# A change to a kernel

A Trainium2 kernel in raw Bass. Each change is traced through the code before it is run; then its result is given, and at the end why.

## The inputs

The reference program's inputs, by name, type and shape:

~~~text
L0_attn_x: float32 [8, 512, 512]
L0_attn_qkv_w: float32 [1536, 512]
L0_attn_qkv_norm_w: float32 [512]
L0_attn_proj_w: float32 [512, 512]
L0_attn_proj_norm_w: float32 [512]
L0_attn_norm_w: float32 [512]
L0_attn_s: float32 [16]
L0_ffn_W1: float32 [2048, 512]
L0_ffn_W2: float32 [512, 2048]
L0_ffn_W3: float32 [2048, 512]
~~~

## The kernel

This version passes the check below. Parts that the changes do not touch are left out, as marked.

~~~python
from contextlib import ExitStack
import numpy as np
import concourse.bass as bass
from concourse import mybir
ALU = mybir.AluOpType
ACT = mybir.ActivationFunctionType
AX = mybir.AxisListType
F32 = mybir.dt.float32
F16 = mybir.dt.float16
I32 = mybir.dt.int32
P = 128
EXPONENT = 0x7F800000
LN_EPS = 1e-5
RMS_EPS = float(np.finfo(np.float32).eps)
OUT_NORM_EPS = 1e-6
TINY = 1e-30
X_SCALE = 2.0 ** 11
W_SCALE = 2.0 ** 15
PRE_SCALE = 2.0 ** 14
QKV_SCALE = 2.0 ** 6
SCORE_SCALE = 2.0 ** -20
STATE_SCALE = 2.0 ** -23
def macaron_kernel(nc, x, qkv_w, qkv_norm_w, proj_w, proj_norm_w, norm_w, s, w1, w2, w3, out):
    B, T, D = x.shape
    H = w1.shape[0]
    HEADS = s.shape[0]
    HD = D // HEADS
    TT = T // P
    KT = D // P
    HT = H // P
    HG = P // HD
    GROUPS = HEADS // HG
    QKV_T = 3 * D // P
    PROJ_T = D // P
    QK_SCALE = float(HD) ** -0.5
    STAGES = 4
    FOURTHS = 4
    BUTTERFLIES = HT.bit_length() - 2
    CHUNKS = 4
    TERNS = 4
    assert (D, T, HG, QKV_T, PROJ_T, HT) == (512, 512, 4, 12, 4, 16)
    HID_SCALE = W_SCALE / D / 4
    FAST = 3
    PAIRS = HT // 2
    HALF = T // 2
    COMBOS = 7
    OUTS = 7
    ctx = ExitStack()
    with ctx:
        def sb(name, shape, dt=F32):
            return ctx.enter_context(nc.sbuf_tensor(name, shape, dt))
        def sem(name):
            return ctx.enter_context(nc.semaphore(name))
        w1t = sb("w1t", [P, 2, KT, H], F16)
        w3t = sb("w3t", [P, 2, KT, H], F16)
        w2t = sb("w2t", [P, HT, 2, D], F16)
        wqkv = sb("wqkv", [P, KT, 3 * D], F16)
        mask = sb("mask", [P, HEADS, P])
        xin = sb("xin", [P, TT, D])
        xt_whole = sb("xt", [P, KT * T])
        xt = xt_whole[:].bitcast(F16).rearrange("p (s a k t) -> p s a k t", s=2, a=2, k=KT)
        zt = sb("zt", [P, 2, KT, T], F16)
        cent = sb("cent", [P, 3, D])
        centred = cent[:, 0]
        halves = cent[:, 1:3].bitcast(F16).rearrange("p b (a d) -> p b a d", a=2)
        tern = cent[:].rearrange("p b d -> p (b d)").bitcast(F16).rearrange("p (r d) -> p r d", d=D)
        sizes = dict(x1=TT * D, hid=2 * D, gate=D, hfull=D, x2=TT * D, yt=KT * T, qs=HG * T // 2, ks=HG * T // 2,
                     kdec=(TT - 1) * P, flow=T, sc=2 * HG * P, state=(TT - 1) * HD, state_parts=(TT - 1) * HD,
                     states=HG * (TT - 1) * HD // 2)
        early_use = sizes["x1"] + sizes["hid"] + sizes["gate"] + sizes["hfull"] + KT * H + 2 * T
        late = dict(hid_f32=8 * P, streamed=2 * 3 * HALF, u_sums=2 * HALF)
        tail = dict(lam_t=GROUPS * P, junk=T, ident=P, hadamard=P, kept=2 * T)
        late_from = sum(sizes.values())
        work = sb("work", [P, max(late_from + sum(late.values()), early_use + sum(tail.values()))])
        at, offsets, start = {}, {}, 0
        for name, n in sizes.items():
            offsets[name] = start
            at[name] = work[:, start:start + n]
            start += n
        start = late_from
        for name, n in late.items():
            at[name] = work[:, start:start + n]
            start += n
        start = early_use
        for name, n in tail.items():
            at[name] = work[:, start:start + n]
            start += n
        x1 = at["x1"].rearrange("p (t d) -> p t d", t=TT)
        x2 = at["x2"].rearrange("p (t d) -> p t d", t=TT)
        yt = at["yt"].bitcast(F16).rearrange("p (s a k t) -> p s a k t", s=2, a=2, k=KT)
        hid = at["hid"].bitcast(F16).rearrange("p (b a t) -> p b a t", b=2, a=2)
        gate, hfull, flow = at["gate"], at["hfull"], at["flow"]
        plain_area = work[:, offsets["hid"]:offsets["hid"] + sizes["hid"] + sizes["gate"] + sizes["hfull"]]
        n_combos = 2 * COMBOS * P
        combos = plain_area[:, 0:n_combos].bitcast(F16).rearrange("p (b a i t) -> p b a i t", b=2, a=2, i=COMBOS)
        hid_f32 = at["hid_f32"].rearrange("p (i t) -> p i t", i=8)
        w2_sums = at["hid_f32"].rearrange("p (i d) -> p i d", i=4)
        streamed = at["streamed"].bitcast(F16).rearrange("p (b a i d) -> p b a i d", b=2, a=2, i=3)
        u_sums = at["u_sums"].rearrange("p (b d) -> p b d", b=2)
        junk = at["junk"]
        BLOCKS = 3
        qs = at["qs"].bitcast(F16).rearrange("p (h t) -> p h t", h=HG)
        ks = at["ks"].bitcast(F16).rearrange("p (h t) -> p h t", h=HG)
        wproj = at["qs"].bitcast(F16).rearrange("p (k d) -> p k d", k=KT)
        kdec = at["kdec"].bitcast(F16).rearrange("p (a e) -> p a e", a=2)
        sc = at["sc"].bitcast(F16).rearrange("p (b a h t) -> p b a h t", b=2, a=2, h=HG)
        q_parts = sb("q_parts", [P, 2, T], F16)
        k_parts = sb("k_parts", [P, 2, T], F16)
        k_turned_parts = sb("k_turned_parts", [P, 2, TT, P], F16)
        kT = sb("kT", [P, T])
        parts_dram = nc.dram_tensor("parts_dram", [2, 2, P, 2, T], F16, kind="Internal").ap()
        x1_dram = nc.dram_tensor("x1_dram", [B, P, TT, D], F32, kind="Internal").ap()
        x2_dram = nc.dram_tensor("x2_dram", [B, P, TT, D], F32, kind="Internal").ap()
        hid_dram = nc.dram_tensor("hid_dram", [HT, P, 2, T], F16, kind="Internal").ap()
        wproj_dram = nc.dram_tensor("wproj_dram", [P, KT, D], F16, kind="Internal").ap()
        w2_dram = nc.dram_tensor("w2_dram", [PAIRS, P, 2, 3, HALF], F16, kind="Internal").ap()
        norm_dram = nc.dram_tensor("norm_dram", [B, TT, P, 2 * D], F16, kind="Internal").ap()
        def rows_of(f):
            if f.n == 2 * B - 1:
                return x1
            whole = at["yt"] if f.x is yt else xt_whole[:]
            return whole.rearrange("p (t d) -> p t d", t=TT)
        def values(buffer):
            return buffer.rearrange("p t d -> p (t d)").bitcast(F16).rearrange("p (t g a e) -> p t g a e", t=TT, g=GROUPS, a=2)
        state = at["state"].rearrange("p (c e) -> p c e", c=TT - 1)
        state_parts = at["state_parts"].bitcast(F16).rearrange("p (a c e) -> p a c e", a=2, c=TT - 1)
        states = at["states"].bitcast(F16).rearrange("p (h c e) -> p h c e", h=HG, c=TT - 1)
        state_dram = nc.dram_tensor("state_dram", [2, P, 2, TT - 1, HD], F16, kind="Internal").ap()
        first = sizes["x1"] + sizes["hid"] + sizes["gate"] + sizes["hfull"]
        w2n = work[:, first:first + KT * H].rearrange("p (t h) -> p t h", t=KT)
        wst = work[:, first:first + 16 * D].rearrange("p (r d) -> p r d", r=16)
        early = w2t[:].rearrange("p j a d -> p (j a d)").bitcast(F32)
        n_stage = STAGES * 2 * D
        stage = early[:, 0:n_stage].rearrange("p (b m d) -> p b m d", b=STAGES, m=2)
        x_next = mask[:].rearrange("p h t -> p (h t)").rearrange("p (t d) -> p t d", t=TT)
        qst = x_next
        w2f = [xt_whole[:]] + [w2n[:, t, :] for t in range(KT - 1)]
        w_parts = [q_parts[:], k_parts[:]] + [v.bitcast(F16).rearrange("p (a d) -> p a d", a=2)
                                              for v in (kT[:], at["lam_t"])]
        keep = ([wqkv[:].rearrange("p k d -> p (k d)")[:, 2 * T * i:2 * T * (i + 1)] for i in range(6)]
                + [at["kept"].bitcast(F16)[:, 2 * T * i:2 * T * (i + 1)] for i in range(2)]
                + [at["x1"].bitcast(F16)[:, 2 * T * i:2 * T * (i + 1)] for i in range(4)]
                + [work[:, first + KT * H + T * i:first + KT * H + T * (i + 1)].bitcast(F16) for i in range(2)])
        w2_parts = [v.bitcast(F16).rearrange("p (j a d) -> p j a d", a=2, d=P)
                    for v in (kT[:], at["lam_t"], cent[:, 1], cent[:, 2])]
        first_hid = [v.rearrange("p (a t) -> p a t", a=2) for v in keep] + [hid[:, 0], hid[:, 1]]
        spill = [q_parts[:], k_parts[:]]
        f16_pair = [v.bitcast(F16).rearrange("p (a t) -> p a t", a=2) for v in (gate, hfull, kT[:])]
        second_hid = ([f16_pair[0], f16_pair[1], q_parts[:], k_parts[:], f16_pair[2]] + first_hid[12:16]
                      + [f16_pair[0], f16_pair[1]] + first_hid[12:16] + [f16_pair[0]])
        ident = at["ident"]
        hadamard = at["hadamard"].bitcast(F16).rearrange("p (b j) -> p b j", b=2)
        bits_p, bits_j = cent[:, 1, 0:P].bitcast(I32), cent[:, 1, P:2 * P].bitcast(I32)
        hadamard_f32 = cent[:, 0, 0:P]
        first_cent = zt[:].rearrange("p a k t -> p (a k t)").bitcast(F32).rearrange("p (t d) -> p t d", t=TT)
        lam_rev = sb("lam_rev", [P, TT - 1, HEADS])
        lam_out = sb("lam_out", [P, TT - 1, HEADS])
        lift, lower = sb("lift", [P, HEADS]), sb("lower", [P, HEADS])
        lower_col = sb("lower_col", [P, GROUPS])
        lam_T = sb("lam_T", [P, GROUPS])
        qnw_row = sb("qnw_row", [P, D])
        nw_row = sb("nw_row", [P, D])
        pw_row = sb("pw_row", [P, D])
        s_row = sb("s_row", [P, HEADS])
        s_col = sb("s_col", [P, GROUPS])
        small = k_turned_parts[:].rearrange("p a c e -> p (a c e)").bitcast(F32)
        rows = small[:, 0:64].rearrange("p (i j m) -> p i j m", i=2, j=HT)
        row_ss = small[:, 64:96].rearrange("p (j m) -> p j m", j=HT)
        row_sc = small[:, 96:128].rearrange("p (j m) -> p j m", j=HT)
        g_scale = sb("g_scale", [P, HT])
        l_scale = sb("l_scale", [P, HT])
        f2 = sb("f2", [P, HT])
        ss2 = sb("ss2", [P, KT, 4])
        tops = sb("tops", [P, 2])
        top_all = sb("top_all", [P, 2])
        ones2, top_pair = cent[0:2, 0, 0:P], cent[0:2, 0, P:P + 2]
        half = sb("half", [P, 4])
        w2_scale = sb("w2_scale", [P, 1])
        asum, asum_all = small[:, 128:144], small[:, 144:160]
        tiny = sb("tiny", [P, 16])
        ffn_unscale = sb("ffn_unscale", [P, 1])
        o_scale = sb("o_scale", [P, 1])
        proj_scale = sb("proj_scale", [P, 1])
# ... lines 184 to 192 left out
        def bank(name):
            return ctx.enter_context(nc.psum_tensor(name, [P, 512], F32))
# ... lines 195 to 201 left out
        g_ready, l_ready, d_ready = sem("g_ready"), sem("l_ready"), sem("d_ready")
        d_step = sem("d_step")
        gate_ready, hfull_ready = sem("gate_ready"), sem("hfull_ready")
# ... lines 205 to 221 left out
        hid_back = [sem(f"hid_back{j}") for j in range(HT)]
        flipped2 = [sem("flipped2_even"), sem("flipped2_odd")]
        x1_back = [sem(f"x1_back{t}") for t in range(TT)]
        k_turned, kd_f32, kd_hi, kd_lo = sem("k_turned"), sem("kd_f32"), sem("kd_hi"), sem("kd_lo")
# ... lines 226 to 249 left out
        ORDER = [("ffn1", 0), ("ffn1", 1), ("ffn1", 2), ("ffn1", 3), ("ffn2", 0), ("ffn1", 4), ("ffn2", 1), ("ffn2", 2),
                 ("ffn1", 5), ("ffn2", 3), ("ffn1", 6), ("ffn2", 4), ("ffn1", 7), ("ffn2", 5), ("ffn2", 6), ("ffn2", 7)]
        PER = 3 * HT
        def add(slots, at, steps):
            slots.setdefault(at, []).extend(steps)
        def feed_forward(n, slots):
            base = PER * (n - 2)
            which, batch = ORDER[n]
            finish = [("resid", t) for t in range(TT)]
            steps = [("begin", n)]
            for j in range(HT):
# ... lines 261 to 272 left out
                steps += slots.get(base + 3 * j + 2, [])
                if n == FAST - 1 and j >= 2 and j % 2 == 0:
                    steps += [("w2sums", j // 2 - 1)]
            if n == FAST - 1:
                steps += [("w2sums", PAIRS - 1)]
            return steps + ([("back", (batch, 0)), ("back", (batch, 1))] if which == "ffn2" else [])
        def fast_feed_forward(n, slots):
            base = PER * (n - 2)
            which, batch = ORDER[n]
            last = n == 2 * B - 1
            steps = [("begin", n)]
            for s_half in range(2):
                for p in range(PAIRS):
                    slot = base + (HT + PAIRS) * s_half + 3 * p
                    steps += [("hgate", (s_half, p)), ("w2stream", PAIRS * s_half + p)] + slots.get(slot, []) + [("hlin", (s_half, p))]
                    if which == "ffn2" and not last and p == PAIRS - 1:
                        steps += [("back", (batch, s_half))]
                    if n == FAST and s_half == 0 and p == 0:
                        steps += [("begin", n - 1), ("down", HT - 1)] + [("resid", t) for t in range(TT)] + [("begin", n)]
                    steps += [("hlow", (s_half, p, 0))] + slots.get(slot + 1, []) + [("hlow", (s_half, p, 1))]
# ... lines 293 to 296 left out
                    elif s_half:
                        steps += [("hdown", (0, PAIRS - 1)), ("hout", 0), ("resid", 0), ("resid", 1)] + slots.get(slot + 2, [])
                    elif n > FAST:
                        steps += [("begin", n - 1), ("hdown", (1, PAIRS - 1)), ("hout", 1), ("resid", 2), ("resid", 3), ("begin", n)]
                        steps += slots.get(slot + 2, [])
# ... lines 302 to 306 left out
        def norm_steps(key):
            return ([[("stat", key)], [("prep", (key, 0))]]
                    + [[("split", (key, t - 1)), ("prep", (key, t))] for t in range(1, TT)] + [[("split", (key, TT - 1))]])
        def attention_slots():
            slots, taken = {}, {}
            def norm(at, key):
                if key[0] in ("ffn1", "qkv"):
                    for t in range(TT):
                        add(slots, at - 2 + t // 2, [("rows", (key, t))])
                for i, steps in enumerate(norm_steps(key)):
                    assert at + i not in taken, (key, at + i, taken[at + i])
                    taken[at + i] = key
                    add(slots, at + i, steps)
            for b in range(B):
# ... lines 321 to 352 left out
                for t in range(TT):
                    add(slots, out_norm - 5 + t if b < B - 1 else end + 10 + t, [("rows", (("ffn2", b), t))])
                norm(out_norm, ("ffn2", b))
            add(slots, 4, [("early", 3)])
            for at, n in LATE_STORES.items():
# ... lines 358 to 364 left out
        FIRST_NORM, PERIOD, GROUP_PERIOD = -13, 78, 12
        LATE_STORES = {3: 1, 103: 3, 150: 4, 195: 5, 339: 8, 483: 11}
        SCALED = [slice(j, j + 1) for j in range(4)] + [slice(j, j + 2) for j in range(4, HT, 2)]
        def chunks_in(j):
            return 16 if j == 0 else 32 * (j // STAGES) + (16 if j % STAGES == 0 else 32)
        def gained(j):
            return 1 + next(n for n, js in enumerate(SCALED) if j < js.stop)
        def scaled(j, m):
            return gained(j) + (1 if j else m)
# ... lines 374 to 451 left out
        CHUNK_ORDER = (0, 2, 1, 3)
        SAME_HOME = {9: 0, 10: 1, 11: 5, 12: 6, 13: 7, 14: 8, 15: 9}
        SLOTS = attention_slots()
        STEPS = first_steps(SLOTS)
        for n in range(2, FAST):
            STEPS += feed_forward(n, SLOTS)
        for n in range(FAST, 2 * B):
            STEPS += fast_feed_forward(n, SLOTS)
        def bank_use(step, arg):
            if step == "v":
                return arg[1] % 2, 2
            if step in ("turn", "proj"):
                return arg[1] % 2, 1
            if step == "pv":
                return 1, 1
            return {"q": (0, 2), "k": (0, 2), "score": (0, 1), "kv": (1, 1)}.get(step)
# ... lines 468 to 485 left out
        def filled(step, arg):
            return USES[step, arg]
        def squares_before(t, scaled):
            return max(2 * t - 1, 0) if not scaled else 2 * t + (2 if t < TT - 1 else 1)
        def copied(step, arg, b):
            return COPIED[step, arg][b]
        def operand_of(n):
            return zt if n == 1 else yt if n % 2 else xt
        def token_tile(operand, t):
            if operand is zt:
                return zt[:, :, :, P * t:P * (t + 1)]
            return operand[:, t // 2, :, :, P * (t % 2):P * (t % 2 + 1)]
        def all_tokens(operand, part, k):
            return zt[:, part, k, :] if operand is zt else operand[:, :, part, k, :]
        def tiles_before(n):
            return HT * min(n, FAST) + 2 * HT * max(n - FAST, 0)
        def steps_before(n):
            return (HT - 1) * min(n, FAST) + 2 * (PAIRS - 1) * max(n - FAST, 0)
        def downs_before(n):
            return TT * min(n, FAST) + 2 * TT * max(n - FAST, 0)
        def pairs_before(n, s_half, p):
            return PAIRS * (2 * (n - FAST) + s_half) + p
        def halves_before(n, s_half):
            return 2 * (n - FAST) + s_half
        def wait_for_pair(engine, q):
            h, p = divmod(q, PAIRS)
            if p == PAIRS - 1:
                engine.wait_ge(d_ready, downs_before(FAST) + TT * (h + 1))
            else:
                engine.wait_ge(d_step, steps_before(FAST) + (PAIRS - 1) * h + p + 1)
        class FeedForward:
            def __init__(self, n):
                self.n, (self.which, self.batch), self.x = n, ORDER[n], operand_of(n)
        def norm_source(key):
            kind, b = key
            if kind == "ffn1":
                return {1: x_next, 2: x_next, 3: x1}.get(b, xin)
            return x1 if kind == "qkv" else x2
        def flips(key, t):
            return 16 * (2 * (NORM[key] - 1) + t // 2 + 1)
        def outputs_before(n):
            return sum(1 for which, _ in ORDER[:n] if which == "ffn2")
        def halves_of(n, t):
            return [slice(0, D // 2), slice(D // 2, D)] if n == 2 * B - 1 and t == TT - 1 else [slice(0, D)]
        def tokens_out(f):
            return (xin, x1) if f.which == "ffn1" else (rows_of(f), rows_of(f))
        def wait_for_rows(engine, f, s_half):
            if f.which == "ffn1":
                engine.wait_ge(x_loaded, 16 * f.batch)
                engine.wait_ge(x1_stored, 16 * f.batch)
            else:
                engine.wait_ge(x2_back[s_half], 16 * (f.batch + 1))
        def hidden(n, j):
            return first_hid[j] if n == 0 else hid[:, j % 2]
        block = ctx.enter_context(nc.Block())
        @block.sync
        def _(sp):
            def load_chunk(j):
                for m, mat in enumerate((w1, w3)):
                    sp.dma_start(stage[:, j % STAGES, m, :], mat[P * j:P * (j + 1), :]).then_inc(w_loaded[j % STAGES], 16)
            def quarter(q):
                src = qkv_w[q * D:(q + 1) * D, :] if q < 3 else proj_w
                return src.rearrange("(c p) d -> p c d", p=P)
            def load_quarter(q):
                for half in range(2):
                    rows_h = slice(2 * half, 2 * half + 2)
                    if q:
                        sp.wait_ge(q_sum, 2 * q - 1 + half)
                    sp.dma_start(qst[:, rows_h, :], quarter(q)[:, rows_h, :]).then_inc(qst_loaded[half], 16)
            def load_w2(t, half):
                cols = slice(half * H // 2, (half + 1) * H // 2)
                sp.dma_start(w2n[:, t, cols], w2[P * t:P * (t + 1), cols]).then_inc(w2_loaded[t], 16)
# ... lines 558 to 564 left out
            def operand_free(n):
                if n >= 4:
                    sp.wait_ge(l_ready, tiles_before(n - 1))
                    if ORDER[n - 2][0] == "ffn2":
                        sp.wait_ge(y_stored, 16 * outputs_before(n - 1))
            for step, arg in STEPS:
# ... lines 571 to 618 left out
                elif step == "reload":
# ... lines 620 to 630 left out
                    sp.dma_start(second_hid[j], hid_dram[j]).then_inc(hid_back[j], 16)
                elif step == "resid" and f.batch == B - 1 and f.which == "ffn2":
                    for i, cols in enumerate(halves_of(n, arg)):
                        if arg % 2:
# ... lines 635 to 638 left out
                elif step == "store" or (step == "resid" and arg == TT - 1 and n not in LATE_STORES.values()):
                    done = FeedForward(arg) if step == "store" else f
                    sp.wait_ge(res_done, TT * (done.n + 1))
                    if done.which == "ffn2":
                        sp.dma_start(out_tiles[bass.ds(done.batch * TT, TT)].rearrange("t p d -> p t d"), rows_of(done)
                                     ).then_inc(y_stored, 16)
# ... lines 645 to 661 left out
                elif step == "back":
                    batch, s_half = arg
                    if n < 2 * B - 1:
                        sp.wait_ge(l_ready, tiles_before(n) + (HT * (s_half + 1) if n >= FAST else HT))
                    sp.wait_ge(x2_stored, 16 * (batch + 1))
                    two = slice(2 * s_half, 2 * s_half + 2)
# ... lines 668 to 743 left out
                elif step == "split":
                    key, t = arg
                    sp.wait_ge(ln_lo, TT * (NORM[key] - 1) + (t + 1))
                    turned = halves[:, t % 2].rearrange("p a d -> p (a d)")
                    if key[0] == "ffn2":
                        sp.dma_start(norm_dram[key[1], t], turned).then_inc(flipped[t % 2], 16)
                    else:
# ... lines 751 to 760 left out
                elif step == "unpark":
                    batch, t = arg
                    sp.wait_ge(flipped[t % 2], flips(("ffn2", batch), t))
                    target = operand_of(ORDER.index(("ffn2", batch)))
                    operand_free(ORDER.index(("ffn2", batch)))
                    sp.dma_start_transpose(token_tile(target, t).rearrange("p a k t -> p (a k) t"), norm_dram[batch, t]
                                           ).then_inc(flipped2[batch % 2], 16)
            sp.wait_ge(y_stored, 16 * (B - 1 + TT + 1))
        @block.gpsimd
        def _(pool):
            chain = [0]
            def link(ins):
                chain[0] += 1
                ins.then_inc(pool_chain, 1)
                pool.wait_ge(pool_chain, chain[0])
# ... lines 776 to 782 left out
            for step, arg in STEPS:
# ... lines 784 to 816 left out
                elif step == "w2sums":
                    p = arg
                    pool.wait_ge(d_step, steps_before(FAST - 1) + p + 1)
                    pool.wait_ge(w2_final_lo, HT)
                    if p:
# ... lines 822 to 857 left out
        def _(act):
# ... lines 859 to 864 left out
            def sum_squares(v, out, done):
                if squares:
                    act.wait_ge(*squares[-1])
                nc.scalar.activation(junk, v, ACT.Square, accum_out=out).then_inc(done, 1)
                squares.append((done, 1 + sum(1 for d, _ in squares if d is done)))
            def square_sum(a, t, scaled):
                i = squares_before(t, scaled)
                if scaled:
                    act.wait_ge(o_scaled, TT * a + t + 1)
                if i >= 2:
                    act.wait_ge(o_stats, 2 * TT * a + i - 1)
                sums = o_squares[:, TT * scaled + t:TT * scaled + t + 1]
                nc.scalar.activation(squares_out[:, i % 2], x2[:, t, :], ACT.Square, accum_out=sums).then_inc(o_stats, 1)
            for step, arg in STEPS:
# ... lines 879 to 972 left out
                elif step == "hgate":
                    s_half, p = arg
                    done = tiles_before(n) + HT * s_half + 2 * p
                    act.wait_ge(g_ready, done + 2)
                    if n == FAST and s_half + p == 0:
                        act.wait_ge(w2_sum_lo, 2 * PAIRS)
                    for e, tile in enumerate((p, p + PAIRS)):
                        act.wait_ge(lo_ready, done if n == FAST and s_half + p == 0 else done - 1 + e)
                        nc.scalar.activation(hid_f32[:, 2 * e:2 * e + 2].rearrange("p i t -> p (i t)"),
                                             g_bank[:, HALF * e:HALF * (e + 1)], ACT.Silu,
                                             scale=g_scale[:, tile:tile + 1]).then_inc(gate_ready, 1)
                elif step == "hlin":
# ... lines 985 to 988 left out
                    else:
                        act.wait_ge(d_ready, downs_before(FAST))
                    nc.scalar.copy(combos[:, q % 2, 0, 0:COMBOS:COMBOS - 1], hid_f32[:, 1:8:6]).then_inc(hi_ready, 1)
                    act.wait_ge(hid_sums, 3 * q + 3)
                    nc.scalar.copy(combos[:, q % 2, 0, 1:COMBOS - 1], hid_f32[:, 2:7]).then_inc(hi_ready, 1)
                elif step == "hout":
                    h = halves_before(n, arg)
                    act.wait_ge(d_ready, downs_before(FAST) + 4 * h + 1)
                    if h:
                        act.wait_ge(rows_added, h)
# ... lines 999 to 1034 left out
                elif step == "v":
# ... lines 1036 to 1038 left out
                    if t == 0 and batch:
                        act.wait_ge(x2_stored, 16 * batch)
                        act.wait_ge(ln_norm, TT * (NORM["ffn2", batch - 1] + 1))
                    nc.scalar.mul(values(x2)[:, t, :, 0, :],
                                  a_bank[b][:].rearrange("p (g e) -> p g e", g=GROUPS), QKV_SCALE / X_SCALE).then_inc(a_free[b], 1)
# ... lines 1044 to 1079 left out
        def _(dve):
            chain = [0]
            def link(ins):
                chain[0] += 1
                ins.then_inc(dve_chain, 1)
                dve.wait_ge(dve_chain, chain[0])
            def power(out, in_, flip):
                if flip:
                    return nc.vector.tensor_scalar(out.bitcast(I32), in_.bitcast(I32), EXPONENT, EXPONENT,
                                                   ALU.bitwise_and, ALU.bitwise_xor)
                return nc.vector.tensor_scalar(out.bitcast(I32), in_.bitcast(I32), EXPONENT, None, ALU.bitwise_and)
            def inverse_norm(out, ss, doublings=0):
                link(nc.vector.tensor_scalar(out.bitcast(I32), ss.bitcast(I32), 24, None, ALU.logical_shift_right))
                return nc.vector.tensor_scalar(out.bitcast(I32), out.bitcast(I32), -float(1 << 23), float(189 + doublings << 23),
                                               ALU.mult, ALU.add)
            dve.wait_ge(pool_const, 2)
            for step, arg in STEPS:
# ... lines 1097 to 1257 left out
                elif step == "low":
# ... lines 1259 to 1261 left out
                    nc.vector.tensor_tensor(parts[:, 1, :], hfull, parts[:, 0, :], ALU.subtract).then_inc(lo_ready, 1)
                elif step == "resid" and n < FAST:
                    t = arg
                    dve.wait_ge(d_ready, n * TT + (t + 1))
# ... lines 1266 to 1304 left out
                elif step == "hout":
                    s_half, h = arg, halves_before(n, arg)
                    src, dst = tokens_out(f)
                    down = downs_before(FAST) + 4 * h
                    first_rows, second_rows = 2 * s_half + 1, 2 * s_half
                    p6_p1, p7, p4_p5, p2_p3 = d_bank
# ... lines 1311 to 1316 left out
                    def evict(rows, cols, bank, added):
                        nc.vector.scalar_tensor_tensor(out=dst[:, rows, cols], in0=bank[:, cols], scalar=ffn_unscale[:],
                                                       in1=added[:, rows, cols], op0=ALU.mult, op1=ALU.add).then_inc(u_done, 1)
# ... lines 1320 to 1322 left out
                    if h:
                        dve.wait_ge(res_done, TT * FAST + 2 * h)
                    nc.vector.scalar_tensor_tensor(out=u_sums[:, 1], in0=p7[:, 0:HALF], scalar=ffn_unscale[:], in1=u_sums[:, 0],
                                                   op0=ALU.mult, op1=ALU.add).then_inc(u_done, 1)
# ... lines 1327 to 1436 left out
                    nc.vector.scalar_tensor_tensor(out=k_parts[:, 1, :], in0=a_bank[b][:], scalar=QKV_SCALE / X_SCALE,
                                                   in1=k_parts[:, 0, :], op0=ALU.mult, op1=ALU.subtract).then_inc(a_free[b], 1)
                elif step == "v":
                    t = arg[1]
                    b, fill = filled(step, arg)
                    dve.wait_ge(a_ready[b], fill)
                    dve.wait_ge(a_free[b], copied(step, arg, b) + 1)
                    v = values(x2)[:, t]
                    nc.vector.scalar_tensor_tensor(out=v[:, :, 1, :], in0=a_bank[b][:].rearrange("p (g e) -> p g e", g=GROUPS),
                                                   scalar=QKV_SCALE / X_SCALE, in1=v[:, :, 0, :], op0=ALU.mult,
                                                   op1=ALU.subtract).then_inc(a_free[b], 1)
                elif step == "kturn":
                    ag = arg[0] * GROUPS + arg[1]
                    dve.wait_ge(k_turned, 16 * (ag + 1))
                    if ag:
                        dve.wait_ge(kd_lo, ag)
                    turned = kT[:, 0:(TT - 1) * P]
                    link(nc.vector.tensor_tensor(turned.rearrange("p (c e) -> p c e", c=TT - 1), k_turned_parts[:, 0, 0:TT - 1, :],
                                                 k_turned_parts[:, 1, 0:TT - 1, :], ALU.add))
                    decayed = turned.rearrange("p (c h d) -> p c h d", c=TT - 1, h=HG)
                    rates = lam_rev[:, :, HG * arg[1]:HG * (arg[1] + 1)].rearrange("p c (h a) -> p c h a", a=1)
                    nc.vector.tensor_tensor(decayed, decayed, rates.to_broadcast([P, TT - 1, HG, HD]), ALU.mult).then_inc(kd_f32, 1)
                elif step == "kdlow":
                    ag = arg[0] * GROUPS + arg[1]
                    dve.wait_ge(kd_hi, ag + 1)
                    nc.vector.tensor_tensor(kdec[:, 1, :], kT[:, 0:(TT - 1) * P], kdec[:, 0, :], ALU.subtract).then_inc(kd_lo, 1)
                elif step == "score":
                    a, g, c = arg
                    n_sc = TT * (a * GROUPS + g) + c
                    b, fill = filled(step, arg)
                    dve.wait_ge(a_ready[b], fill)
                    if n_sc:
                        dve.wait_ge(sc_lo, n_sc)
                    masked = flow.rearrange("p (h t) -> p h t", h=HG)
                    nc.vector.scalar_tensor_tensor(out=masked, in0=a_bank[b][:].rearrange("p (h t) -> p h t", h=HG),
                                                   scalar=SCORE_SCALE, in1=mask[:, HG * g:HG * (g + 1), :], op0=ALU.mult,
                                                   op1=ALU.mult).then_inc(a_free[b], 1)
                elif step == "sclow":
                    a, g, c = arg
                    n_sc = TT * (a * GROUPS + g) + c
                    masked = flow.rearrange("p (h t) -> p h t", h=HG)
                    dve.wait_ge(sc_hi, n_sc + 1)
                    nc.vector.tensor_tensor(sc[:, c % 2, 1], masked, sc[:, c % 2, 0], ALU.subtract).then_inc(sc_lo, 1)
                elif step == "state":
                    g = arg[1]
                    ag = arg[0] * GROUPS + g
                    b, _ = filled("kv", arg)
                    dve.wait_ge(a_free[b], copied("kv", arg, b) + 1)
                    for c in range(1, TT - 1):
                        if c > 1:
                            dve.wait_ge(state_done, (TT - 2) * ag + (c - 1))
                        nc.vector.scalar_tensor_tensor(out=state[:, c, :], in0=state[:, c - 1, :], scalar=lam_T[:, g:g + 1],
                                                       in1=state[:, c, :], op0=ALU.mult, op1=ALU.add).then_inc(state_done, 1)
                    dve.wait_ge(state_hi, ag + 1)
                    nc.vector.tensor_tensor(state_parts[:, 1], state, state_parts[:, 0], ALU.subtract).then_inc(state_lo, 1)
                elif step == "pv":
                    a, g, c = arg
                    b, fill = filled(step, arg)
                    dve.wait_ge(a_ready[b], fill)
                    turns = a_bank[b][:].rearrange("p (r e) -> p r e", r=4)
                    o = x2[:, c, P * g:P * (g + 1)]
                    if c == 0:
                        nc.vector.tensor_reduce(o, turns[:, 1:3].rearrange("p a e -> p e a"), AX.X, ALU.add).then_inc(a_free[b], 1)
                    else:
                        done = 2 * ((a * GROUPS + g) * (TT - 1) + c - 1)
                        nc.vector.tensor_tensor(o.rearrange("p (h e) -> p h e", h=HG), turns[:, 0].rearrange("p (h e) -> p h e", h=HG),
                                                lam_out[:, c - 1, HG * g:HG * (g + 1)].rearrange("p (h a) -> p h a", a=1)
                                                .to_broadcast([P, HG, HD]), ALU.mult).then_inc(o_sum, 1)
                        dve.wait_ge(o_sum, done + 1)
                        nc.vector.tensor_tensor(o, turns[:, 1], o, ALU.add).then_inc(o_sum, 1)
                        dve.wait_ge(o_sum, done + 2)
                        nc.vector.tensor_tensor(o, turns[:, 2], o, ALU.add).then_inc(a_free[b], 1)
                elif step == "proj":
                    a, t = arg
                    b, fill = filled(step, arg)
                    dve.wait_ge(a_ready[b], fill)
                    added = x1 if a == B - 1 else x2
                    if added is x2:
                        dve.wait_ge(x1_back[t], 16 * (a + 1))
                    nc.vector.scalar_tensor_tensor(out=x2[:, t, :], in0=a_bank[b][:],
                                                   scalar=proj_scale[:], in1=added[:, t, :], op0=ALU.mult,
                                                   op1=ALU.add).then_inc(a_free[b], 1)
        @block.tensor
        def _(pe):
            pe.wait_ge(pool_const, 1)
            def take(step, arg):
                b, _ = USES[step, arg]
                free = copied(step, arg, b)
                if free:
                    pe.wait_ge(a_free[b], free)
                return b
            for step, arg in STEPS:
                if step == "begin":
                    f = FeedForward(arg)
                    n = f.n
                elif step == "warm":
                    for _ in range(arg):
                        nc.tensor.matmul(d_bank[0][:, 0:P], ident, ident, start=True, stop=True)
                elif step == "top_turn":
                    pe.wait_ge(w2_tops, 1)
                    nc.tensor.transpose(a_bank[0][0:2, 0:P], tops[:, 0:2], ident).then_inc(w2_tops_turned, 1)
                elif step == "top_spread":
                    pe.wait_ge(w2_top, 1)
                    nc.tensor.matmul(a_bank[1][:, 0:2], ones2, top_pair, start=True, stop=True).then_inc(w2_all, 1)
                elif step == "w2pair":
                    i, banks = arg, pair_bank[arg % 4]
                    if i == 0:
                        pe.wait_ge(dve_const, 2)
                        for b in range(4):
                            pe.wait_ge(w2_turned[b], 16 * (KT if b < 2 else KT - 1))
                    elif i == 3:
                        pe.wait_ge(gate_ready, 2 * HT)
                        pe.wait_ge(hfull_ready, 2 * HT)
                    elif i >= 4:
                        pe.wait_ge(w2_final_lo, 2 * (i - 3))
                        if i == 4:
                            for b in (2, 3):
                                pe.wait_ge(w2_turned[b], 16 * KT)
                    for second in range(2):
                        for j, sign in ((i, 0), (i + HT // 2, second)):
                            for part in range(2):
                                ins = nc.tensor.matmul(banks[second][:], hadamard[:, sign, :], w2t[:, j, part, :],
                                                       start=(j == i and part == 0), stop=(j > i and part == 1))
                    ins.then_inc(w2_had, 1)
                elif step in ("gate", "lin"):
                    j = arg
                    src = f.x
                    wt, dst, done = (w1t, g_bank, g_ready) if step == "gate" else (w3t, l_bank, l_ready)
                    if step == "gate" and j == 0:
                        if n == 0:
                            pe.wait_ge(w_turned[0], 16)
                            for t in range(TT):
                                pe.wait_ge(x_low, t + 1)
                                block_t = slice(P * t, P * (t + 1))
                                for k in range(KT):
                                    for wp, xp in ((0, 0), (0, 1), (1, 0)):
                                        ins = nc.tensor.matmul(dst[:, block_t], wt[:, wp, k, 0:P], token_tile(src, t)[:, xp, k],
                                                               start=(k == 0 and wp == xp), stop=(k == KT - 1 and wp == 1))
                            ins.then_inc(done, 1)
                            continue
                        else:
                            for t in (2, 3):
                                pe.wait_ge(flipped[t % 2], flips(("ffn1", f.batch), t))
                    if n == 0:
                        tile = 2 * j + (step == "lin")
                        pe.wait_ge(w_turned[tile % 4], 16 * (tile // 4 + 1))
                    if n or j:
                        pe.wait_ge(gate_ready if step == "gate" else hfull_ready, n * HT + j)
                    for k in range(KT):
                        for wp, xp in ((0, 0), (0, 1), (1, 0)):
                            ins = nc.tensor.matmul(dst[:], wt[:, wp, k, P * j:P * (j + 1)], all_tokens(src, xp, k),
                                                   start=(k == 0 and wp == xp), stop=(k == KT - 1 and wp == 1))
                    ins.then_inc(done, 1)
                elif step == "down":
                    j = arg
                    if n == 1:
                        parts = second_hid[j]
                        pe.wait_ge(hid_back[j], 16)
                    else:
                        parts = hidden(n, j)
                        pe.wait_ge(lo_ready, n * HT + (j + 1))
                    if n == 0:
                        pe.wait_ge(w2_final_lo, max(2 * j + 1, 12) if j < HT // 2 else HT)
                    for t in range(TT):
                        if j == 0 and n:
                            pe.wait_ge(res_done, (n - 1) * TT + t + 1)
                        for hp, wp in ((0, 0), (0, 1), (1, 0)):
                            ins = nc.tensor.matmul(d_bank[t][:], parts[:, hp, P * t:P * (t + 1)], w2t[:, j, wp, :],
                                                   start=(j == 0 and hp == wp), stop=(j == HT - 1 and hp == 1))
                        if j == HT - 1:
                            ins.then_inc(d_ready, 1)
                    if j < HT - 1:
                        ins.then_inc(d_step, 1)
                elif step in ("hgate", "hlin"):
                    s_half, p = arg
                    done = tiles_before(n) + HT * s_half + 2 * p
                    wt, dst, ready, copied_out = ((w1t, g_bank, g_ready, gate_ready) if step == "hgate"
                                                  else (w3t, l_bank, l_ready, hfull_ready))
                    if step == "hgate" and p == 0:
                        if f.which == "ffn1":
                            for t in (2 * s_half, 2 * s_half + 1):
                                pe.wait_ge(flipped[t % 2], flips(("ffn1", f.batch), t))
                        else:
                            pe.wait_ge(flipped2[f.batch % 2], 16 * TT * (f.batch // 2 + 1))
                    pe.wait_ge(copied_out, done)
                    for e, tile in enumerate((p, p + PAIRS)):
                        for k in range(KT):
                            for wp, xp in ((0, 0), (0, 1), (1, 0)):
                                ins = nc.tensor.matmul(dst[:, HALF * e:HALF * (e + 1)], wt[:, wp, k, P * tile:P * (tile + 1)],
                                                       f.x[:, s_half, xp, k, :], start=(k == 0 and wp == xp),
                                                       stop=(k == KT - 1 and wp == 1))
                        ins.then_inc(ready, 1)
                elif step == "hdown":
                    s_half, p = arg
                    q, h = pairs_before(n, s_half, p), halves_before(n, s_half)
                    pe.wait_ge(lo_ready, tiles_before(n) + HT * s_half + 2 * p + 2)
                    pe.wait_ge(w2_streamed[q % 2], 16 * (q // 2 + 1))
                    if p == 0:
                        pe.wait_ge(w2_sum_lo, 2 * PAIRS)
                        pe.wait_ge(res_done, TT * FAST)
                    extra = streamed[:, q % 2]
                    left, right = slice(0, HALF), slice(HALF, D)
                    products = ((0, w2t[:, p, :, left], d_bank[0], left, True),
                                (4, extra[:, :, 2], d_bank[0], right, False),
                                (6, extra[:, :, 0], d_bank[1], left, True),
                                (3, w2t[:, p, :, right], d_bank[2], right, True),
                                (1, extra[:, :, 1], d_bank[2], left, False),
                                (2, w2t[:, p + PAIRS, :, left], d_bank[3], left, True),
                                (5, w2t[:, p + PAIRS, :, right], d_bank[3], right, False))
                    for m, (combo, weights, bank_m, cols, opens) in enumerate(products):
                        if p == 0 and h and opens:
                            pe.wait_ge(u_done, OUTS * (h - 1) + {0: 2, 2: 3, 3: 5, 5: 7}[m])
                        for hp, wp in ((0, 0), (0, 1), (1, 0)):
                            ins = nc.tensor.matmul(bank_m[:, cols], combos[:, q % 2, hp, combo, :], weights[:, wp, :],
                                                   start=(p == 0 and opens and hp == wp), stop=(p == PAIRS - 1 and hp == 1),
                                                   skip_group_check=True)
                        if p == PAIRS - 1 and m in (1, 2, 4):
                            ins.then_inc(d_ready, 1)
                        elif p == PAIRS - 1 and m == COMBOS - 1:
                            ins.then_inc(d_ready, 1)
                    if p < PAIRS - 1:
                        ins.then_inc(d_step, 1)
                elif step == "turn":
                    key, t = arg
                    b, _ = filled(step, arg)
                    if t < 3:
                        pe.wait_ge(ln_norm, t + 1 if t < 2 else TT)
                    else:
                        pe.wait_ge(first_norm, 1)
                    for k in range(KT):
                        ins = nc.tensor.transpose(turn_bank[t][:, P * k:P * (k + 1)], first_cent[:, t, P * k:P * (k + 1)], ident)
                    ins.then_inc(a_ready[b], 1)
                elif step == "v":
                    t = arg[1]
                    b = take(step, arg)
                    for k in range(KT):
                        for part in range(2):
                            ins = nc.tensor.matmul(a_bank[b][:], zt[:, part, k, P * t:P * (t + 1)], wqkv[:, k, 2 * D:3 * D],
                                                   start=(k == 0 and part == 0), stop=(k == KT - 1 and part == 1))
                    ins.then_inc(a_ready[b], 1)
                elif step in ("q", "k"):
                    a, g = arg
                    b = take(step, arg)
                    if step == "q" and g == 0:
                        if a == 0:
                            for r in range(TERNS):
                                pe.wait_ge(q_turned[r], 16 * 16 // TERNS)
                        for tokens, t_last in ((slice(0, 3 * P), (1, 2)), (slice(3 * P, T), (3,))):
                            for t in t_last:
                                pe.wait_ge(flipped[t % 2], flips(("qkv", a), t))
                            for k in range(KT):
                                for part in range(2):
                                    ins = nc.tensor.matmul(a_bank[b][:, tokens], wqkv[:, k, 0:P], zt[:, part, k, tokens],
                                                           start=(k == 0 and part == 0), stop=(k == KT - 1 and part == 1))
                        ins.then_inc(a_ready[b], 1)
                        continue
                    col = "qk".index(step) * D + P * g
                    for k in range(KT):
                        for part in range(2):
                            ins = nc.tensor.matmul(a_bank[b][:], wqkv[:, k, col:col + P], zt[:, part, k, :],
                                                   start=(k == 0 and part == 0), stop=(k == KT - 1 and part == 1))
                    ins.then_inc(a_ready[b], 1)
                elif step == "score":
                    a, g, c = arg
                    b = take(step, arg)
                    if c == 0:
                        pe.wait_ge(q_moved, 16 * BLOCKS * (a * GROUPS + (g + 1)))
                        pe.wait_ge(k_moved, 16 * BLOCKS * (a * GROUPS + (g + 1)))
                    for h in range(HG):
                        ins = nc.tensor.matmul(a_bank[b][:, P * h:P * (h + 1)], ks[0:BLOCKS * HD, h, P * c:P * (c + 1)],
                                               qs[0:BLOCKS * HD, h, P * c:P * (c + 1)], start=True, stop=True)
                    ins.then_inc(a_ready[b], 1)
                elif step == "kv":
                    a, g = arg
                    b = take(step, arg)
                    pe.wait_ge(kd_lo, a * GROUPS + (g + 1))
                    if g == 0:
                        pe.wait_ge(a_free[1 - b], copied("v", (a, TT - 2), 1 - b) + 2)
                    v = values(x2)
                    for c in range(TT - 1):
                        for kp, vp in ((0, 0), (0, 1), (1, 0)):
# ... lines 1718 to 1748 left out
_INS = ["L0_attn_x", "L0_attn_qkv_w", "L0_attn_qkv_norm_w", "L0_attn_proj_w", "L0_attn_proj_norm_w", "L0_attn_norm_w",
        "L0_attn_s", "L0_ffn_W1", "L0_ffn_W2", "L0_ffn_W3"]
def kernel(**inputs):
# ... lines 1752 to 1757 left out
    for name in _INS:
        a = _np.ascontiguousarray(inputs[name])
        arrays[f"in_{name}_dram"] = a
        args.append(nc.dram_tensor(f"in_{name}_dram", a.shape, _mybir.dt.from_np(a.dtype), kind="ExternalInput").ap())
    args.append(nc.dram_tensor("out_0_dram", inputs["L0_attn_x"].shape, _mybir.dt.float32, kind="ExternalOutput").ap())
# ... lines 1763 to 1765 left out
~~~

## The check

Each version is built for the chip and then run in the instruction-level simulator with its race detector on. The run must end, and the outputs must be finite and agree with the reference within bounds. A version can fail by a data race, a semaphore race, a deadlock, NaN or inf, wrong values, a read of memory that it has not written, or a refusal by the build. The simulator fills memory that was never written with NaN and refuses most reads of bytes that still belong to an earlier tile. The race detector takes semaphore waits and drains, with what follows from them, as order. Queue order serves between TensorE's matmuls and transposes, except in the row-tile case below; on another engine it does not order a compute instruction's write after an earlier compute instruction's read, whatever the distance. It also counts as data races, when nothing orders them, two engines on one PSUM bank and 32-partition quadrant, reads included; two matmuls from different row tiles of one tiling mode into one bank and quadrant; and two Pool instructions in which different Q7 cores both read or both write the same 16 partitions, the cores being counted from each operand's start partition. A wait on an engine's compute instruction covers its earlier compute instructions. Most reads of SBUF or PSUM bytes last written under another tensor's name are refused, padding included.

## Change 1, to the kernel above

~~~diff
--- before.py
+++ after.py
@@ -40,7 +40,7 @@
     TERNS = 4
     assert (D, T, HG, QKV_T, PROJ_T, HT) == (512, 512, 4, 12, 4, 16)
     HID_SCALE = W_SCALE / D / 4
-    FAST = 3
+    FAST = 15
     PAIRS = HT // 2
     HALF = T // 2
     COMBOS = 7
~~~

### Trace

1. The diff has one hunk: `FAST = 3` becomes `FAST = 15`. It touches both step generators, the counting helpers (`tiles_before`, `steps_before`, `downs_before`, `pairs_before`, `halves_before`), the timing of `w2sums`, and every `n < FAST` or `n == FAST` branch. No shape or allocation is formed from it in the printed lines.

2. Which passes change form? `ORDER` has 16 entries, so B = 8. `for n in range(2, FAST)` now runs `feed_forward` for n = 2..14, and `fast_feed_forward` runs only for n = 15. Previously plain passes were n = 0, 1, 2, all `("ffn1", ...)`. The plain passes now include n = 4, 6, 7, 9, 11, 13, 14, which are `ffn2`.

3. Do slots still line up? The plain form uses `base + 3*j + 2`, up to base + 47. The fast form uses base + 24·s_half + 3·p, also up to base + 47. `base` is 48·(n-2) in both. Parts of `feed_forward`, `fast_feed_forward` and `attention_slots` are left out, but the period is equal.

4. Do the counters agree? `tiles_before(4)` was 48 + 32 = 80 and is now 64, matching one `g_ready` per plain tile. `tiles_before(15)` is 240. The last pass adds 32. `downs_before(15)` is 60, and plain `down` gives four `d_ready` per pass. `steps_before(15)` is 225, with 15 `d_step` per plain pass. `hdown` waits `res_done` for 60, the count after pass 14. These close.

5. Can the product-sum setup hang? `w2sums` now waits `d_step` at `steps_before(14) + p + 1` = 211..218, which pass 14 supplies with downs 0..7. It is emitted in pass 14, from j = 2, with the last after j = 15. `hgate` waits `w2_sum_lo` for 16 at n = 15. No cycle shows in the printed lines.

6. Where do hidden tiles go for n = 4? `hidden(n, j)` returns `hid[:, j % 2]`, with `lo_ready` waited at 64 + j + 1. That suits any plain n. `hid` shares space with `combos`, whose only user is now pass 15.

7. Which operand does the gate of n = 4 read? `operand_of(4)` is `xt`, since 4 is even and not 1. The plain gate multiplies with `all_tokens(src, xp, k)` = `xt[:, :, part, k, :]`, shape [128, 2, 256], already used by n = 2.

8. Who writes those bytes for n = 4? For `ffn2`, `split` writes `norm_dram` and counts `flipped`. Then `unpark` issues `sp.dma_start_transpose(token_tile(target, t)..., norm_dram[batch, t]).then_inc(flipped2[batch % 2], 16)`, with target `operand_of(ORDER.index(("ffn2", 0)))` = `xt`. Completion is therefore `flipped2[0]` at 64 after four tiles.

9. Does TensorE wait for that? In `hgate` it does: `pe.wait_ge(flipped2[f.batch % 2], 16 * TT * (f.batch // 2 + 1))`. The plain `gate` at j = 0, n ≠ 0 has only `for t in (2, 3): pe.wait_ge(flipped[t % 2], flips(("ffn1", f.batch), t))`. For n = 4 the batch is 0, and that names the `ffn1` norm of batch 0. `NORM` is left out. With that norm first, as `flips` subtracting one suggests, the value for t = 2 is at most a small count passed long before. It says nothing about the transposes into `xt`.

10. Does another wait order it indirectly? The gate also waits `gate_ready` at 4·16 + 0 = 64, raised by ScalarE after pass 3's gates, which depend on `yt`. `down` waits `lo_ready`, `d_ready` consumers and `res_done`, all fed by pass 3 or by the racing gate itself. `back` waits `x2_stored` and `l_ready`, not `flipped2`. Sitting earlier in SP's list does not by itself show TensorE that the transposes have landed: the Trainium skill's DMA page says only the full completion increment shows the data has landed, and even DMAs on one queue are not ordered. Attention lines 1718 to 1748 of TensorE are left out; no printed line there or elsewhere outside `hgate` waits on `flipped2`.

11. What about the later plain `ffn2` passes? n = 6 (batch 1) waits `flips(("ffn1", 1), t)`, again old. n = 7, 9, 11, 13 and 14 repeat it. Passes with `ffn1` name their own norm and remain ordered.

12. Could output rows clash too? `back` at n < FAST waits `l_ready` for `tiles_before(n) + HT`, so `rows_of(f)` overwrites `xt` only after the pass's lins. That closes. Residual lines 1266 to 1304 are left out and not judged.

13. Weighing: the certain fault is the write by the `unpark` transposes against TensorE's read of `xt` in pass 4, unordered on every schedule. Stale operands and wrong values could follow from it, but the detector works on order and meets the race first. The forecast is a data race on SBUF.

Verdict before the run: it fails with a data race (chance of passing: 4 in 100).

### Result

The version failed with a data race.

~~~text
RaceCondition: Single-core race (core 0)
READ(work) without proper synchronization with prior op WRITE(work) that updates flipped2_even to 80, but this READ only waited on flipped2_even >= 64. The prior op is SDMA packets on HWDGE queue of SP (qSPDynamicHW) engines 0,1,2,3,4,5,6,7,8,9,10,11,12,13,14,15 (#423 on engine 0).
Prior Instruction I-880 :  SP DmaTransposeAnt wait:S[l_ready]>=96 out=[dt.float16@work_set+12288:[[31232, 128], [256, 8], [1, 128]]] in=[dt.float16@norm_dram_set+1048576:[[1024, 128], [1, 1024]]] tile_src_rows=16 tile_src_cols=128  update:S[flipped2_even]+=16
Current Instruction I-17520 :  PE Matmult wait:S[gate_ready]>=112 out=[dt.float32@g_bank_set:[[512, 128], [1, 512]]] in=[dt.float16@work_set+12288:[[31232, 128], [2048, 2], [1, 256]], dt.float16@w1t_set:[[16384, 128], [1, 128]]] start_tensor_calc=True stop_tensor_calc=False tile_size=(128, 128) tile_position=(0, 0) 
~~~

## Trying a fix

Steps 9 and 11 found it. `gate_ready` >= 112 is 7 * 16, so the reader is pass 7, batch 2. The transpose raises `flipped2_even` to 80; the read is ordered only after 64, batch 0's count. It needs `flipped2[0]` >= 128, at the plain gate's first matmul.

~~~diff
--- before.py
+++ after.py
@@ -1575,4 +1575,6 @@
                             ins.then_inc(done, 1)
                             continue
+                        elif f.which == "ffn2":
+                            pe.wait_ge(flipped2[f.batch % 2], 16 * TT * (f.batch // 2 + 1))
                         else:
                             for t in (2, 3):
~~~

Every plain `ffn2` gate now waits for all four transposes of its batch, with the count `hgate` uses; `ffn1` gates are unchanged. `operand_free` holds later transposes behind earlier passes' `l_ready`, so the counts should neither deadlock nor race. The main risk is the plain `resid`, mostly left out: it ran only for `ffn1` before, and may take `xin` and `x1` instead of the `rows_of(f)` rows, giving a race or wrong values. Chance of passing: 42 in 100.

The patched version passed the check.

The pass confirms that the missing wait was the reported fault, and that the forecast's worry over left-out `resid` lines, a guess, brought no failure in the check; the patched version was not run on a chip. The patch cures the fault with the count `hgate` uses. All of the change stays. The first gate of a plain `ffn2` pass now cannot overlap its own transposes. The passing run did not test which `ffn2` passes needed the wait.

## Why change 1 failed

The Trainium skill's DMA page decides it: only the full completion increment shows that a DMA's data has landed. Before the change, pass 7 ran `hgate`, whose own `flipped2` wait protected this read. A chip is exposed as well, since TensorE could multiply stale bytes; this was not run.

The trace in hindsight. Step 9 decided it: the plain `gate` lacks the `flipped2` wait of `hgate`. Step 11 includes the reported pass, n = 7.

Step 13 places the certain, first-met race at "TensorE's read of `xt` in pass 4", which the run does not bear out. The message names a later pass, whose operand is `yt`, and shows batch 0's full count already ordered before the read, without naming the wait that orders it. Passes 4 and 6 were not reported.

Step 9's "at most a small count" guessed at `NORM`, which is left out. Step 10 allowed for hidden TensorE lines, but step 13 dropped that caution. Step 12 left the residual lines unjudged; the patched version passed with them as they stand.

To carry over. When a threshold moves passes from one code path to another, compare the operand-arrival waits of both paths for each kind of pass moved. The reader of a DMA-filled operand must be ordered after the full count of the operand's own transfers, by its own wait or through other waits that imply it.
